# A change to a kernel

A Trainium2 kernel in Tile for eight cores. Each change is traced through the code before it is run; then its result is given, and at the end why.

## The inputs

From the reference program:

~~~python
kernel_name = 'mk_xattn_ffn_d1_seqx_r4_490dae'
~~~

The reference program's inputs, by name, type and shape, before any split over the cores:

~~~text
x: bfloat16 [2, 1024, 256]
ctx_1024: bfloat16 [2, 77, 256]
L0_xattn_W_attn: bfloat16 [256, 768]
L0_xattn_b_attn: bfloat16 [768]
L0_xattn_W_proj: bfloat16 [256, 256]
L0_xattn_b_proj: bfloat16 [256]
L0_ffn_W_fc: bfloat16 [1024, 256]
L0_ffn_ln_w: bfloat16 [1024]
L0_ffn_ln_b: bfloat16 [1024]
L0_ffn_W_proj: bfloat16 [256, 1024]
~~~

## The kernel

This version passes the check below.

~~~python
from contextlib import ExitStack
from concourse import bass, mybir
BF = mybir.dt.bfloat16
F32 = mybir.dt.float32
I32 = mybir.dt.int32
AL = mybir.AluOpType
AF = mybir.ActivationFunctionType
AX = mybir.AxisListType
EXT = 80
NK = 9
NEG = -1e30
UNITS = [[[0, 1], [2, 3, 4]], [[0, 1], [2, 3], [4, 5], [6, 7, 8]]]
def input_shard_spec():
    return {"x": ("core_a", None, None), "ctx_1024": ("core_a", None, None)}
def kernel(tc, ins, outs):
    nc = tc.nc
    with ExitStack() as es:
        Kern(tc, nc, ins, outs[0], es).run()
class Kern:
    def __init__(self, tc, nc, ins, out, es):
        self.tc, self.nc, self.ins, self.out = tc, nc, ins, out
        self.cp = es.enter_context(tc.sbuf_pool(name="const", bufs=1))
        self.wk = es.enter_context(tc.sbuf_pool(name="work", bufs=3))
        self.pp = es.enter_context(tc.sbuf_pool(name="pt", bufs=4))
        self.ps_s = es.enter_context(tc.psum_pool(name="ps_s", bufs=3))
        self.ps_a = es.enter_context(tc.psum_pool(name="ps_a", bufs=1))
        self.ps_m = es.enter_context(tc.psum_pool(name="ps_m", bufs=1))
    def ct(self, shape, dt, name):
        return self.cp.tile(shape, dt, name=name)
    def pm(self):
        return self.ps_m.tile([128, 512], F32, name="pm")
    def loads(self):
        nc, ins, ct = self.nc, self.ins, self.ct
        x, ctx, b_attn = ins["x"], ins["ctx_1024"], ins["L0_xattn_b_attn"]
        w_proj = ins["L0_xattn_W_proj"]
        self.xt = ct([128, 8, 256], BF, "xt")
        xv = x[0].rearrange("(t p) d -> p t d", p=128)
        def xl(eng, t2):
            eng.dma_start(out=self.xt[:, 2 * t2:2 * t2 + 2, :], in_=xv[:, 2 * t2:2 * t2 + 2, :])
        self.wa = ct([128, 2, 768], BF, "wa")
        self.brow = ct([4, 128], BF, "brow")
        self.ctxs = ct([77, 256], BF, "ctxs")
        self.bvv = ct([128, 3, 256], BF, "bvv")
        self.wTf = ct([128, 2, 1024], BF, "wTf")
        self.wTo = ct([128, 8, 256], BF, "wTo")
        self.wp = ct([128, 4, 256], BF, "wp")
        self.lnr = ct([16, 128], BF, "lnr")
        self.ones_f = ct([1, 2], F32, "ones_f")
        nc.vector.memset(self.ones_f[:], 0.0)
        dmy = ct([1, 2], F32, "dmy")
        nc.scalar.activation(out=dmy[:], in_=self.ones_f[:], func=AF.Exp)
        self.wrm = ct([128, 512], BF, "wrm")
        nc.vector.memset(self.wrm[:], 0.0)
        xl(nc.sync, 0)
        nc.scalar.dma_start(out=self.brow[:], in_=b_attn[0:512].rearrange("(t p) -> t p", p=128))
        xl(nc.sync, 1)
        nc.scalar.dma_start(out=self.ctxs[:], in_=ctx[0])
        nc.sync.dma_start(out=self.wa[:], in_=ins["L0_xattn_W_attn"].rearrange("(k p) c -> p k c", p=128))
        xl(nc.scalar, 2)
        nc.sync.dma_start(out=self.bvv[:], in_=b_attn[512:768].rearrange("(o q c) -> o q c", o=1, q=1).broadcast_to([128, 3, 256]))
        xl(nc.scalar, 3)
        nc.sync.dma_start(out=self.lnr[0:8, :], in_=ins["L0_ffn_ln_w"].rearrange("(t p) -> t p", p=128))
        nc.sync.dma_start(out=self.lnr[8:16, :], in_=ins["L0_ffn_ln_b"].rearrange("(t p) -> t p", p=128))
        nc.sync.dma_start_transpose(out=self.wTo[:], in_=ins["L0_ffn_W_proj"][:, :])
        nc.sync.dma_start_transpose(out=self.wTf[:], in_=ins["L0_ffn_W_fc"][:, :])
        nc.vector.memset(self.wp[:].rearrange("p a b -> p (a b)").bitcast(F32), 0.0)
        wpv = w_proj.rearrange("(g h r) d -> h r g d", g=4, h=4, r=16)
        for h in range(4):
            nc.sync.dma_start(out=self.wp[32 * h:32 * h + 16, :, :], in_=wpv[h])
        nc.sync.dma_start(out=self.wp[16:17, 0, :], in_=ins["L0_xattn_b_proj"].rearrange("(o c) -> o c", o=1))
    def consts(self):
        nc, ct = self.nc, self.ct
        IS = self.IS = ct([128, 160], BF, "IS")
        self.ident = IS[:, 0:128]
        V = self.V = ct([128, NK, 16, 32], BF, "V")
        self.Vi = V[:].rearrange("p k h c -> p (k h c)").bitcast(I32)
        pidx = ct([128, 1], I32, "pidx")
        nc.gpsimd.iota(pidx[:], pattern=[[0, 1]], base=0, channel_multiplier=1)
        nc.gpsimd.memset(IS[:, 0:128], 1.0)
        nc.gpsimd.affine_select(out=IS[:, 0:128], in_=IS[:, 0:128], pattern=[[1, 128]], compare_op=AL.is_equal, fill=0.0, base=0, channel_multiplier=-1)
        xi = ct([128, 212], F32, "xi")
        nc.gpsimd.iota(xi[:].rearrange("p (a b) -> p a b", b=4), pattern=[[1, 53], [0, 4]], base=-21, channel_multiplier=0, allow_small_or_imprecise_dtypes=True)
        ii = ct([128, 2, 32], F32, "ii")
        nc.gpsimd.iota(ii[:], pattern=[[0, 2], [1, 32]], base=0, channel_multiplier=0, allow_small_or_imprecise_dtypes=True)
        self.mhalf = ct([128, 2], F32, "mhalf")
        nc.gpsimd.memset(self.mhalf[:], -0.5)
        rowm = self.rowm = ct([128, 2], F32, "rowm")
        nc.gpsimd.memset(rowm[:], 1.0)
        nc.gpsimd.affine_select(out=rowm[:, 0:1], in_=rowm[:, 0:1], pattern=[[0, 1]], compare_op=AL.is_ge, fill=0.0, base=-80, channel_multiplier=1)
        nc.gpsimd.affine_select(out=rowm[:, 1:2], in_=rowm[:, 1:2], pattern=[[0, 1]], compare_op=AL.is_ge, fill=0.0, base=76, channel_multiplier=-1)
        self.onec0 = ct([128, 1], F32, "onec0")
        nc.gpsimd.tensor_tensor(out=self.onec0[:], in0=rowm[:, 0:1], in1=rowm[:, 1:2], op=AL.add)
        nc.gpsimd.memset(self.Vi[:, 512:1536], 0x3F803F80)
        j = self.j = nc.gpsimd.partition_id() % 4
        nc.gpsimd.tensor_copy(out=IS[:, 128:160], in_=IS[:, 0:128].rearrange("p (g u) -> p g u", u=4)[:, :, bass.ds(j, 1)])
        self.xnT = ct([128, 2, 1152], BF, "xnT")
        self.KT = ct([128, 2, 1152], BF, "KT")
        nc.vector.memset(self.xnT[:, :, 0:EXT], 0.0)
        nc.vector.memset(self.xnT[:, :, 1104:1152], 0.0)
        nc.vector.memset(self.KT[:, :, 64:EXT], 0.0)
        nc.vector.memset(self.KT[:, :, 1104:1152], 0.0)
        nc.vector.memset(self.KT[:, :, 592:640], 0.0)
        nc.vector.memset(self.xnT[:, :, 592:640], 0.0)
        self.onesf = ct([128, 1], F32, "onesf")
        nc.vector.memset(self.onesf[:], 1.0)
        self.ones = ct([128, 128], BF, "ones")
        nc.vector.memset(self.ones[:], 1.0)
        c32i = ct([128, 2], I32, "c32i")
        nc.vector.tensor_single_scalar(c32i[:, 0:1], pidx[:], 31, op=AL.bitwise_and)
        nc.vector.tensor_scalar(out=c32i[:, 1:2], in0=pidx[:], scalar1=4, scalar2=1, op0=AL.logical_shift_right, op1=AL.bitwise_and)
        cf = ct([128, 4], F32, "cf")
        nc.vector.tensor_copy(out=cf[:, 1:2], in_=c32i[:, 0:1])
        nc.vector.tensor_copy(out=cf[:, 3:4], in_=c32i[:, 1:2])
        nc.vector.tensor_scalar(out=cf[:, 2:3], in0=cf[:, 3:4], scalar1=-1.0, scalar2=1.0, op0=AL.mult, op1=AL.add)
        self.lext = ct([128, 212], BF, "lext")
        nc.vector.tensor_scalar(out=self.lext[:], in0=xi[:], scalar1=cf[:, 1:2], scalar2=None, op0=AL.is_equal)
        self.LL = ct([128, 208], BF, "LL")
        nc.gpsimd.tensor_copy(out=self.LL[:], in_=self.lext[:, bass.ds(3 - j, 208)])
        self.cc = (cf, xi, ii)
    def consts_b(self):
        nc, ct = self.nc, self.ct
        cf, xi, ii = self.cc
        self.pmk = ct([128, 2, 128], BF, "pmk")
        nc.gpsimd.tensor_copy(out=self.pmk[:], in_=cf[:, 2:4].unsqueeze(2).broadcast_to([128, 2, 128]))
        self.R = ct([128, 2, 32], BF, "R")
        nc.gpsimd.tensor_scalar(out=self.R[:], in0=ii[:], scalar1=cf[:, 1:2], scalar2=NEG, op0=AL.is_le, op1=AL.mult)
    def consts2(self):
        nc = self.nc
        nc.gpsimd.tensor_copy(out=self.V[:, 0, :, 16:32], in_=self.onec0[:].unsqueeze(1).broadcast_to([128, 16, 16]))
        nc.gpsimd.memset(self.Vi[:, 1536:2304], 0x3F803F80)
    def consts3(self):
        nc = self.nc
        nc.vector.tensor_scalar(out=self.bvv[:, 0, :], in0=self.bvv[:, 0, :], scalar1=self.rowm[:, 0:1], scalar2=None, op0=AL.mult)
    def ln_stats(self, tp):
        nc = self.nc
        st = self.wk.tile([128, 2, 6], F32, name="st")
        mv = self.wk.tile([128, 2, 2], F32, name="mv")
        for q in range(2):
            nc.vector.bn_stats(out=st[:, q, :], in_=self.xt[:, 2 * tp + q, :])
        for q in range(2):
            nc.vector.bn_aggr(out=mv[:, q, :], in_=st[:, q, :])
        ve = self.wk.tile([128, 2], F32, name="ve")
        nc.vector.tensor_scalar_add(ve[:], mv[:, :, 1], 1e-5)
        rs = self.wk.tile([128, 2], F32, name="rs")
        nc.gpsimd.tensor_tensor(out=rs[:], in0=ve[:], in1=self.mhalf[:], op=AL.pow)
        self.lnd[tp] = (mv, rs)
    def slot(self):
        return self.ps_s.tile([128, 2, 512], F32, name="sps")
    def warm(self, n):
        t = self.pm()
        for _ in range(n):
            self.nc.tensor.matmul(t[:], lhsT=self.wrm[:, 0:128], rhs=self.wrm[:], start=True, stop=True)
    def T1(self, t, pt):
        nc = self.nc
        for hf in range(2):
            nc.tensor.matmul(pt[:, 160 * hf:160 * hf + 160], lhsT=self.xn[t // 2][t % 2][:, 128 * hf:128 * hf + 128], rhs=self.IS[:], start=True, stop=True, skip_group_check=True)
        ptv = pt[:, 0:320].rearrange("p (h c) -> p h c", h=2)
        nc.scalar.copy(out=self.xnT[:, :, EXT + 128 * t:EXT + 128 * t + 128], in_=ptv[:, :, 0:128])
        nc.scalar.copy(out=self.xqT[:, :, 32 * t:32 * t + 32], in_=ptv[:, :, 128:160])
    def ln_norm(self, tp, eng=None):
        mv, rs = self.lnd[tp]
        self.xn[tp] = []
        for q in range(2):
            xn = self.wk.tile([128, 256], BF, name="xn%d" % q)
            (eng or self.nc.vector).tensor_scalar(out=xn[:], in0=self.xt[:, 2 * tp + q, :], scalar1=mv[:, q, 0:1], scalar2=rs[:, q:q + 1], op0=AL.subtract, op1=AL.mult)
            self.xn[tp].append(xn)
    def ln_T(self, tp, split):
        self.ln_Tm(tp)
        self.ln_Te(tp, split)
    def ln_Tm(self, tp):
        nc = self.nc
        pt = self.slot()
        self.tpt = pt
        for q in range(2):
            for hf in range(2):
                nc.tensor.matmul(pt[:, q, 160 * hf:160 * hf + 160], lhsT=self.xn[tp][q][:, 128 * hf:128 * hf + 128], rhs=self.IS[:], start=True, stop=True, skip_group_check=True)
    def ln_Te(self, tp, split):
        nc = self.nc
        ptv = self.tpt[:, :, 0:320].rearrange("p q (h c) -> p q h c", h=2)
        c0 = EXT + 256 * tp
        xo = self.xnT[:, :, c0:c0 + 256].rearrange("p h (q c) -> p q h c", q=2)
        if split:
            for q in range(2):
                nc.scalar.copy(out=xo[:, q], in_=ptv[:, q, :, 0:128])
        else:
            nc.scalar.copy(out=xo, in_=ptv[:, :, :, 0:128])
        nc.scalar.copy(out=self.xqT[:, :, 64 * tp:64 * tp + 64].rearrange("p h (q c) -> p q h c", q=2), in_=ptv[:, :, :, 128:160])
    def k_proj(self, pk, n, hf, eng="act"):
        nc = self.nc
        for kd in range(2):
            nc.tensor.matmul(pk, lhsT=self.wa[:, kd, 256 + 128 * hf:384 + 128 * hf], rhs=self.xnT[:, kd, EXT + 512 * n:EXT + 512 * n + 512], start=(kd == 0), stop=(kd == 1))
        if eng:
            self.k_ev(pk, n, hf, eng)
    def k_ev(self, pk, n, hf, eng):
        nc = self.nc
        o = self.KT[:, hf, EXT + 512 * n:EXT + 512 * n + 512]
        if eng == "act":
            nc.scalar.activation(out=o, in_=pk, func=AF.Identity, bias=self.bcol[:, 2 + hf:3 + hf])
        else:
            nc.vector.tensor_scalar(out=o, in0=pk, scalar1=self.bcol[:, 2 + hf:3 + hf], scalar2=None, op0=AL.add)
    def k_part(self, pk, n, hf, q):
        c0 = EXT + 512 * n + 256 * q
        for kd in range(2):
            self.nc.tensor.matmul(pk, lhsT=self.wa[:, kd, 256 + 128 * hf:384 + 128 * hf], rhs=self.xnT[:, kd, c0:c0 + 256], start=(kd == 0), stop=(kd == 1), skip_group_check=True)
    def k_pev(self, pk, n, hf, q, act=True):
        c0 = EXT + 512 * n + 256 * q
        if not act:
            self.nc.vector.tensor_scalar(out=self.KT[:, hf, c0:c0 + 256], in0=pk, scalar1=self.bcol[:, 2 + hf:3 + hf], scalar2=None, op0=AL.add)
            return
        self.nc.scalar.activation(out=self.KT[:, hf, c0:c0 + 256], in_=pk, func=AF.Identity, bias=self.bcol[:, 2 + hf:3 + hf])
    def q_mm(self, pq, n):
        nc = self.nc
        for hf in range(2):
            for kd in range(2):
                nc.tensor.matmul(pq[:, 128 * hf:128 * hf + 128], lhsT=self.wa[:, kd, 128 * hf:128 * hf + 128], rhs=self.xqT[:, kd, 128 * n:128 * n + 128], start=(kd == 0), stop=(kd == 1))
    def q_ev(self, pq, n, hf):
        self.nc.vector.scalar_tensor_tensor(out=self.QT[:, hf, :, 128 * n:128 * n + 128], in0=pq[:, 128 * hf:128 * hf + 128].unsqueeze(1).broadcast_to([128, 2, 128]),
                                            scalar=self.bcol[:, hf:hf + 1], in1=self.pmk[:], op0=AL.add, op1=AL.mult)
    def qk1(self):
        pq = self.pm()
        self.q_mm(pq, 1)
        self.q_ev(pq, 1, 0)
        self.q_ev(pq, 1, 1)
        sl = self.slot()
        self.k_proj(sl[:, 0, :], 1, 0, "dve")
    def k_m(self, n, hf, eng):
        self.k_proj(self.pm()[:], n, hf, eng)
    def v_mm(self, pv, ks):
        nc = self.nc
        for q, k in enumerate(ks):
            o = pv[:, 256 * q:256 * q + 256]
            for kd in range(2):
                nc.tensor.matmul(o, lhsT=self.xnT[:, kd, 128 * k:128 * k + 128], rhs=self.wa[:, kd, 512:768], start=(kd == 0), stop=(kd == 1 and k != 0), skip_group_check=True)
            if k == 0:
                nc.tensor.matmul(o, lhsT=self.IS[0:77, 0:128], rhs=self.ctxs[:], start=False, stop=True, skip_group_check=True)
    def v_ev(self, pv, ks, eng=None):
        n = len(ks)
        b0 = 0 if ks[0] == 0 else 1
        o = self.V[:, ks[0]:ks[0] + n, :, 0:16]
        i = pv[:, 0:256 * n].rearrange("p (t h c) -> p t h c", t=n, h=16)
        bb = self.bvv[:, b0:b0 + n, :].rearrange("p t (h c) -> p t h c", h=16)
        if eng is None:
            self.nc.vector.tensor_tensor(out=o, in0=i, in1=bb, op=AL.add)
        else:
            tmp = self.wk.tile([128, 2, 16, 16], F32, name="vtmp")
            self.nc.scalar.copy(out=tmp[:, 0:n], in_=i)
            self.nc.gpsimd.tensor_tensor(out=o, in0=tmp[:, 0:n], in1=bb, op=AL.add)
    def v_proj(self, ks):
        pv = self.pm()
        self.v_mm(pv, ks)
        self.v_ev(pv, ks)
    def kwin(self, s, k):
        lo, hi = 128 * s, 128 * s + 128
        i0 = 0 if k == 0 else 32 * k - 20
        return max(lo, i0), hi, i0
    def s_unit(self, s, g, ui):
        nc = self.nc
        u = UNITS[s][ui]
        hf = g // 2
        wins = [self.kwin(s, k) for k in u]
        offs, o = [], 0
        for a, b, _ in wins:
            offs.append(o)
            o += 2 * (b - a)
        sps = self.slot()
        for q, k in enumerate(u):
            a, b, i0 = wins[q]
            n = b - a
            ml, mh = max(a, i0), min(b, i0 + 32)
            for pi in range(2):
                r = (2 * g + pi) % 4
                rs_ = slice(32 * r, 32 * r + 32)
                ov = sps[:, pi, offs[q]:offs[q] + 2 * n].rearrange("p (h c) -> p h c", h=2)
                nc.tensor.matmul(ov, lhsT=self.KT[rs_, hf, 128 * k:128 * k + 128], rhs=self.QT[rs_, hf, :, a:b], start=(q == 0), stop=False, skip_group_check=True)
            if mh > ml:
                for pi in range(2):
                    r = (2 * g + pi) % 4
                    rs_ = slice(32 * r, 32 * r + 32)
                    ov = sps[:, pi, offs[q]:offs[q] + 2 * n].rearrange("p (h c) -> p h c", h=2)
                    LLs = self.LL[rs_, 0:128] if k == 0 else self.LL[rs_, 80:208]
                    nc.tensor.matmul(ov[:, :, ml - a:mh - a], lhsT=LLs, rhs=self.R[rs_, :, ml - i0:mh - i0], start=False, stop=False, skip_group_check=True)
        self.su[(s, g, ui)] = (sps, wins, offs, o)
    def exp_unit(self, s, g, ui):
        sps, wins, offs, o = self.su[(s, g, ui)]
        P = self.pp.tile([128, 2, 512], BF, name="P")
        self.nc.scalar.activation(out=P[:, :, 0:o], in_=sps[:, :, 0:o], func=AF.Exp, scale=0.25)
        self.pu[(s, g, ui)] = P
    def pv_unit(self, s, g, ui):
        nc = self.nc
        _, wins, offs, o = self.su[(s, g, ui)]
        P = self.pu[(s, g, ui)]
        u = UNITS[s][ui]
        kl = NK if s else 5
        if ui == 0 and (s or g == 0):
            self.acc[s] = self.ps_a.tile([128, 512], F32, name="acc")
        acc = self.acc[s]
        c0 = 0 if s else 128 * g
        for q, k in enumerate(u):
            a, b, i0 = wins[q]
            n = b - a
            for h in range(4):
                pi, par = h // 2, h % 2
                pv = P[:, pi, offs[q] + par * n:offs[q] + par * n + n]
                nc.tensor.matmul(acc[32 * h:32 * h + 32, c0 + a - 128 * s:c0 + b - 128 * s], lhsT=self.V[:, k, 4 * g + h, :], rhs=pv, start=(k == 0 and (s == 1 or g == 0)), stop=(k == kl - 1), skip_group_check=True, tile_position=(0, 32 * h))
    def norm(self, s, g):
        nc = self.nc
        acc, c0 = self.acc[s], 0 if s else 128 * g
        yq = self.wk.tile([128, 4, 32], F32, name="yq")
        nc.vector.transpose(out=yq[:].rearrange("p b c -> p (b c)"), in_=acc[:, c0:c0 + 128])
        rec = self.recs[:, s, g, :]
        nc.vector.reciprocal(out=rec, in_=yq[:, :, 16])
        yn = self.wk.tile([128, 4, 32], BF, name="yn")
        nc.vector.tensor_tensor(out=yn[:], in0=yq[:], in1=rec.unsqueeze(2).broadcast_to([128, 4, 32]), op=AL.mult)
        nc.vector.transpose(out=self.yT[:, s, g, :], in_=yn[:].rearrange("p b c -> p (b c)"))
    def wq_abs(self, w, wid):
        wf = w[:].rearrange("p a b -> p (a b)")
        ab = self.ct([128, 2048], BF, "wabs%d" % wid)
        self.nc.vector.tensor_single_scalar(ab[:].bitcast(I32), wf.bitcast(I32), 0x7FFF7FFF, op=AL.bitwise_and)
        return ab
    def wq_gamma(self, ab, wid):
        nc = self.nc
        pg = self.pm()
        for c in range(4):
            nc.tensor.matmul(pg[:], lhsT=self.ones[:], rhs=ab[:, 512 * c:512 * c + 512], start=(c == 0), stop=(c == 3))
        return pg
    def wq_red(self, pg, wid):
        nc = self.nc
        gs = self.ct([128, 1], F32, "gs%d" % wid)
        nc.vector.tensor_reduce(out=gs[:], in_=pg[:], axis=AX.X, op=AL.add)
        th = self.ct([128, 2], F32, "th%d" % wid)
        nc.vector.tensor_scalar(out=th[:, 0:1], in0=gs[:], scalar1=0.5 / (1024 * 256), scalar2=0.5e-6, op0=AL.mult, op1=AL.add)
        nc.vector.tensor_scalar(out=th[:, 1:2], in0=gs[:], scalar1=-0.5 / (1024 * 256), scalar2=-0.5e-6, op0=AL.mult, op1=AL.add)
        return th
    def wq_cmp(self, w, th, wid):
        nc = self.nc
        wf = w[:].rearrange("p a b -> p (a b)")
        qa = self.ct([128, 2048], BF, "qa%d" % wid)
        qb = self.ct([128, 2048], BF, "qb%d" % wid)
        nc.vector.tensor_scalar(out=qa[:], in0=wf, scalar1=th[:, 0:1], scalar2=None, op0=AL.is_gt)
        nc.vector.tensor_scalar(out=qb[:], in0=wf, scalar1=th[:, 1:2], scalar2=None, op0=AL.is_lt)
        return qa, qb
    def wq_sub(self, eng, q, out, lo, hi):
        eng.tensor_tensor(out=out[:].rearrange("p a b -> p (a b)")[:, lo:hi], in0=q[0][:, lo:hi], in1=q[1][:, lo:hi], op=AL.subtract)
    def lnw_cols(self, pl):
        nc = self.nc
        nc.tensor.matmul(pl, lhsT=self.lnr[:], rhs=self.IS[0:16, 0:16], start=True, stop=True, skip_group_check=True)
        self.lwb = self.ct([128, 16], F32, "lwb")
        nc.vector.tensor_copy(out=self.lwb[:], in_=pl)
        self.lbr = self.ct([128, 8, 128], BF, "lbr")
        nc.gpsimd.tensor_copy(out=self.lbr[:], in_=self.lwb[:, 8:16].unsqueeze(2).broadcast_to([128, 8, 128]))
    def wpr_scale(self, eng, hts):
        for ht in hts:
            eng.tensor_scalar(out=self.wpr[:, ht, 0:256], in0=self.wqT[:, ht, :], scalar1=self.lwb[:, ht:ht + 1], scalar2=None, op0=AL.mult)
    def wcol(self, i):
        nc = self.nc
        p = self.slot()[:, 0, :]
        for ht in range(8):
            l, r = (self.ones[:], self.wpr[:, ht, 0:256]) if i == 0 else (self.lbr[:, ht, :], self.wqT[:, ht, :])
            nc.tensor.matmul(p[:, 0:256], lhsT=l, rhs=r, start=(ht == 0), stop=(ht == 7))
        if i == 0:
            self.cneg = self.ct([128, 256], F32, "cneg")
            nc.vector.tensor_scalar(out=self.cneg[:], in0=p[:, 0:256], scalar1=-1.0, scalar2=None, op0=AL.mult)
        else:
            self.bW = self.ct([128, 256], F32, "bW")
            nc.vector.tensor_copy(out=self.bW[:], in_=p[:, 0:256])
    def post_a(self, s):
        nc = self.nc
        px = self.slot()[:, 0, :] if s else self.pm()
        self.px = getattr(self, "px", {})
        self.px[s] = px
        nc.tensor.matmul(px[:, 0:256], lhsT=self.ident, rhs=self.xown[:, s, :], start=True, stop=False, skip_group_check=True)
        for g in range(3):
            nc.tensor.matmul(px[:, 0:256], lhsT=self.yT[:, s, g, :], rhs=self.wp[:, g, :], start=False, stop=False, skip_group_check=True)
    def post_a2(self, s):
        nc = self.nc
        px = self.px[s]
        nc.tensor.matmul(px[:, 0:256], lhsT=self.yT[:, s, 3, :], rhs=self.wp[:, 3, :], start=False, stop=True, skip_group_check=True)
        st = self.wk.tile([128, 6], F32, name="st1")
        nc.vector.bn_stats(out=st[:], in_=px[:, 0:256])
        mv = self.wk.tile([128, 2], F32, name="mv1")
        nc.vector.bn_aggr(out=mv[:], in_=st[:])
        ve = self.wk.tile([128, 1], F32, name="ve1")
        nc.vector.tensor_scalar_add(ve[:], mv[:, 1:2], 1e-5)
        rs = self.wk.tile([128, 1], F32, name="rs1")
        nc.gpsimd.tensor_tensor(out=rs[:], in0=ve[:], in1=self.mhalf[:, 0:1], op=AL.pow)
        self.pa[s] = (mv, rs)
    def post_bx(self, s):
        nc = self.nc
        px = self.px[s]
        mv, rs = self.pa[s]
        xn = self.xn1[s] = self.wk.tile([128, 256], BF, name="xn1")
        nc.vector.tensor_scalar(out=xn[:], in0=px[:, 0:256], scalar1=mv[:, 0:1], scalar2=rs[:], op0=AL.subtract, op1=AL.mult)
    def post_b(self, s, act):
        nc = self.nc
        pt = px = self.px[s]
        xn = self.xn1[s]
        for hf in range(2):
            nc.tensor.matmul(pt[:, 256 + 128 * hf:384 + 128 * hf], lhsT=xn[:, 128 * hf:128 * hf + 128], rhs=self.ident, start=True, stop=True, skip_group_check=True)
        x2T = self.x2T[s]
        (nc.scalar.copy if act else nc.vector.tensor_copy)(out=x2T[:], in_=pt[:, 256:512].rearrange("p (h c) -> p h c", h=2))
    def post_bb(self, s, add):
        nc = self.nc
        xb, px = self.xb[s], self.px[s]
        if add:
            nc.vector.tensor_tensor(out=xb[:], in0=px[:, 0:256], in1=self.bW[:], op=AL.add)
        else:
            nc.vector.tensor_copy(out=xb[:], in_=px[:, 0:256])
    def post_bw(self, s):
        self.nc.vector.tensor_tensor(out=self.xb[s][:], in0=self.xb[s][:], in1=self.bW[:], op=AL.add)
    def post_c(self, s):
        nc = self.nc
        x2T = self.x2T[s]
        sl = self.slot()
        ph = [sl[:, 0, :], sl[:, 1, :]]
        for hb in range(2):
            for q in range(4):
                ht = hb * 4 + q
                for kd in range(2):
                    nc.tensor.matmul(ph[hb][:, 128 * q:128 * q + 128], lhsT=self.wqf[:, kd, 128 * ht:128 * ht + 128], rhs=x2T[:, kd, :], start=(kd == 0), stop=(kd == 1))
        self.ph[s] = ph
    def post_d(self, s):
        nc = self.nc
        gT = self.gT[s]
        for hb in range(2):
            nc.scalar.activation(out=gT[:, 4 * hb:4 * hb + 4, 0:128], in_=self.ph[s][hb].rearrange("p (a b) -> p a b", a=4), func=AF.Gelu)
    def post_e(self, s):
        nc = self.nc
        gT = self.gT[s]
        pg = (self.ps_a.tile([128, 512], F32, name="acc"))[:]
        po = self.slot()[:, 0, :]
        if s == 0:
            self.guard2(pg)
        for hb in range(2):
            for ht in range(4 * hb, 4 * hb + 4):
                nc.tensor.matmul(pg[:, 0:129], lhsT=gT[:, ht, 0:128], rhs=gT[:, ht, 0:129], start=(ht == 0), stop=(ht == 7), skip_group_check=True)
            for ht in range(4 * hb, 4 * hb + 4):
                nc.tensor.matmul(po[:, 0:256], lhsT=gT[:, ht, 0:128], rhs=self.wpr[:, ht, 0:256], start=(ht == 0), stop=(ht == 7))
        self.pe_[s] = (po, pg)
    def post_f(self, s, dst, mid=None):
        nc = self.nc
        po, pg = self.pe_[s]
        xb = self.xb[s]
        mu = self.wk.tile([128, 4], F32, name="mu")
        junk = self.wk.tile([128, 128], F32, name="junk")
        nc.vector.tensor_scalar(out=mu[:, 0:1], in0=pg[:, 128:129], scalar1=1.0 / 1024, scalar2=None, op0=AL.mult)
        nc.vector.tensor_tensor(out=mu[:, 2:3], in0=mu[:, 0:1], in1=mu[:, 0:1], op=AL.mult)
        nc.vector.scalar_tensor_tensor(out=junk[:], in0=pg[:, 0:128], scalar=1.0 / 1024, in1=self.ident, op0=AL.mult, op1=AL.mult, accum_out=mu[:, 1:2])
        nc.vector.tensor_scalar(out=mu[:, 3:4], in0=mu[:, 1:2], scalar1=mu[:, 2:3], scalar2=1e-5, op0=AL.subtract, op1=AL.add)
        rs2 = self.wk.tile([128, 1], F32, name="rs2")
        nc.gpsimd.tensor_tensor(out=rs2[:], in0=mu[:, 3:4], in1=self.mhalf[:, 0:1], op=AL.pow)
        if mid:
            mid()
        t1 = self.wk.tile([128, 256], F32, name="t1")
        nc.vector.scalar_tensor_tensor(out=t1[:], in0=self.cneg[:], scalar=mu[:, 0:1], in1=po[:, 0:256], op0=AL.mult, op1=AL.add)
        nc.vector.scalar_tensor_tensor(out=dst, in0=t1[:], scalar=rs2[:], in1=xb[:], op0=AL.mult, op1=AL.add)
    def guard(self):
        nc = self.nc
        rv = self.recs[:].rearrange("p a b c -> p (a b c)")
        lo = self.wk.tile([128, 32], BF, name="glo")
        ok = self.wk.tile([128, 32], BF, name="gok")
        okc = self.wk.tile([128, 1], F32, name="gokc")
        nc.vector.tensor_scalar(out=lo[:], in0=rv, scalar1=2.0 ** -60, scalar2=None, op0=AL.is_ge)
        nc.vector.scalar_tensor_tensor(out=ok[:], in0=rv, scalar=2.0 ** 60, in1=lo[:], op0=AL.is_le, op1=AL.mult, accum_out=okc[:])
        self.okc = okc
    def guard2(self, pg):
        self.nc.tensor.matmul(pg[0:1, 200:201], lhsT=self.okc[:], rhs=self.onesf[:], start=True, stop=True, skip_group_check=True)
        self.gpg = pg
    def guard3(self):
        nc = self.nc
        cnti = self.ct([1, 1], I32, "gcnti")
        nc.vector.tensor_copy(out=cnti[:], in_=self.gpg[0:1, 200:201])
        self.cnti = cnti
    def guard4(self):
        self.gv = self.nc.values_load(self.cnti[0:1, 0:1], min_val=0, max_val=4096)
    def slow(self, outt):
        nc, ct = self.nc, self.ct
        kq = ct([128, 4], F32, "s_kq")
        nc.gpsimd.iota(kq[:], pattern=[[1, 4]], base=80, channel_multiplier=4, allow_small_or_imprecise_dtypes=True)
        lim = ct([128, 2], F32, "s_lim")
        nc.gpsimd.tensor_copy(out=lim[:, 0:1], in_=kq[:, bass.ds(self.j, 1)])
        nc.gpsimd.tensor_single_scalar(lim[:, 1:2], lim[:, 0:1], 512.0, op=AL.add)
        kidx = ct([128, 1152], F32, "s_kidx")
        nc.gpsimd.iota(kidx[:], pattern=[[1, 1152]], base=0, channel_multiplier=0, allow_small_or_imprecise_dtypes=True)
        nc.gpsimd.memset(kidx[:, 77:80], 1e9)
        mask = ct([128, 2, 1152], BF, "s_mask")
        S = ct([128, 1152], F32, "s_S")
        P = ct([128, 1152], BF, "s_P")
        PT = ct([128, 9, 128], BF, "s_PT")
        PTf = PT[:].rearrange("p k q -> p (k q)")
        Y = ct([128, 32, 32], BF, "s_Y")
        sm = ct([128, 4], F32, "s_sm")
        QZ = ct([128, 2, 16, 128], BF, "s_QZ")
        nc.gpsimd.memset(QZ[:], 0.0)
        for i in range(8):
            r = slice(32 * (i % 4), 32 * (i % 4) + 32)
            for s in range(2):
                nc.gpsimd.tensor_copy(out=QZ[r, s, 2 * i:2 * i + 2, :], in_=self.QT[r, i // 4, :, 128 * s:128 * s + 128])
        for s in range(2):
            nc.vector.tensor_scalar(out=mask[:, s, :], in0=kidx[:], scalar1=lim[:, s:s + 1], scalar2=NEG, op0=AL.is_gt, op1=AL.mult)
        with self.tc.For_i(0, 32, 1) as e:
            self.slow_head(e, QZ[:].rearrange("p s e q -> p (s e) q"), mask, S, P, PT, PTf, Y, sm)
        for s in range(2):
            for g in range(4):
                ty = self.ps_a.tile([128, 512], F32, name="acc")
                nc.tensor.matmul(ty[:, 0:128], lhsT=Y[:, 16 * s + 4 * g:16 * s + 4 * g + 4, :].rearrange("p h c -> p (h c)"), rhs=self.ident, start=True, stop=True)
                nc.vector.tensor_copy(out=self.yT[:, s, g, :], in_=ty[:, 0:128])
            self.post_a(s)
            self.post_a2(s)
            self.post_bx(s)
            self.post_b(s, False)
            self.post_bb(s, True)
            self.post_c(s)
            self.post_d(s)
            if s == 0:
                self.post_e(0)
                self.post_f(0, outt)
    def slow_head(self, e, QZ, mask, S, P, PT, PTf, Y, sm):
        nc = self.nc
        sl, pm = self.slot(), self.pm()
        mk = mask[:, bass.ds(e // 16, 1), :].rearrange("p a b -> p (a b)")
        q = QZ[:, bass.ds(e, 1), :].rearrange("p a b -> p (a b)")
        for o, c0, n in ((sl[:, 0, :], 0, 512), (sl[:, 1, :], 512, 512), (pm[:, 0:128], 1024, 128)):
            nc.tensor.matmul(o, lhsT=q, rhs=self.KT[:, bass.ds((e // 8) % 2, 1), c0:c0 + n].rearrange("p a b -> p (a b)"), start=True, stop=True)
        nc.vector.tensor_tensor(out=S[:, 0:1024], in0=sl[:].rearrange("p a b -> p (a b)"), in1=mk[:, 0:1024], op=AL.add)
        nc.vector.tensor_tensor(out=S[:, 1024:1152], in0=pm[:, 0:128], in1=mk[:, 1024:1152], op=AL.add)
        nc.vector.tensor_reduce(out=sm[:, 0:1], in_=S[:], axis=AX.X, op=AL.max)
        nc.vector.tensor_single_scalar(sm[:, 1:2], sm[:, 0:1], -0.25, op=AL.mult)
        nc.scalar.activation(out=P[:], in_=S[:], func=AF.Exp, bias=sm[:, 1:2], scale=0.25)
        st, pt = self.slot(), self.pm()
        for k in range(NK):
            o = st[:, k // 4, 128 * (k % 4):128 * (k % 4) + 128] if k < 8 else pt[:, 0:128]
            nc.tensor.matmul(o, lhsT=P[:, 128 * k:128 * k + 128], rhs=self.ident, start=True, stop=True, skip_group_check=True)
        nc.vector.tensor_copy(out=PTf[:, 0:1024], in_=st[:].rearrange("p a b -> p (a b)"))
        nc.vector.tensor_copy(out=PTf[:, 1024:1152], in_=pt[:, 0:128])
        acc = self.ps_a.tile([128, 512], F32, name="acc")
        for k in range(NK):
            nc.tensor.matmul(acc[:, 0:32], lhsT=PT[:, k, :], rhs=self.V[:, k, bass.ds(e % 16, 1), :].rearrange("p a b -> p (a b)"), start=(k == 0), stop=(k == NK - 1))
        nc.vector.reciprocal(out=sm[:, 2:3], in_=acc[:, 16:17])
        nc.vector.tensor_scalar(out=Y[:, bass.ds(e, 1), :].rearrange("p a b -> p (a b)"), in0=acc[:, 0:32], scalar1=sm[:, 2:3], scalar2=None, op0=AL.mult)
    def run(self):
        tc, nc, ct = self.tc, self.nc, self.ct
        self.lnd, self.su, self.pu, self.xn = {}, {}, {}, {}
        self.pa, self.ph, self.pe_, self.xn1 = {}, {}, {}, {}
        outt = [ct([128, 256], BF, "outt%d" % s) for s in range(2)]
        recv = [ct([128, 8, 256], BF, "recv%d" % s) for s in range(2)]
        self.recs = ct([128, 2, 4, 4], F32, "recs")
        self.x2T = [ct([128, 2, 128], BF, "x2T%d" % s) for s in range(2)]
        self.xb = [ct([128, 256], F32, "xb%d" % s) for s in range(2)]
        self.gT = [ct([128, 8, 130], BF, "gT%d" % s) for s in range(2)]
        self.yT = ct([128, 2, 4, 128], BF, "yT")
        self.xqT = ct([128, 2, 256], BF, "xqT")
        self.QT = ct([128, 2, 2, 256], BF, "QT")
        self.bcol = ct([128, 4], F32, "bcol")
        self.wqf = ct([128, 2, 1024], BF, "wqf")
        self.wqT = ct([128, 8, 256], BF, "wqT")
        self.wpr = ct([128, 8, 256], BF, "wpr")
        self.acc = {}
        self.xown = ct([128, 2, 256], BF, "xown")
        x = self.ins["x"]
        with tc.manual_schedule():
            self.loads()
            self.consts()
            self.warm(11)
            pb = self.ps_a.tile([128, 512], F32, name="acc")
            nc.tensor.matmul(pb[:, 0:4], lhsT=self.brow[:], rhs=self.IS[0:4, 0:4], start=True, stop=True, skip_group_check=True)
            for hf in range(2):
                nc.tensor.matmul(pb[:, 64 + 77 * hf:64 + 77 * hf + 77], lhsT=self.ctxs[:, 128 * hf:128 * hf + 128], rhs=self.IS[0:77, 0:77], start=True, stop=True, skip_group_check=True)
            nc.scalar.copy(out=self.bcol[:], in_=pb[:, 0:4])
            nc.scalar.copy(out=self.KT[:, :, 0:77], in_=pb[:, 64:218].rearrange("p (h c) -> p h c", h=2))
            self.ln_stats(0)
            nc.gpsimd.memset(self.Vi[:, 0:512], 0x3F803F80)
            self.ln_stats(1)
            self.ln_norm(0)
            self.ln_norm(1)
            self.consts_b()
            self.consts2()
            self.ln_stats(2)
            self.ln_T(0, True)
            self.ln_T(1, True)
            pq = self.pm()
            ksl = self.slot()
            self.q_mm(pq, 0)
            self.k_part(ksl[:, 0, 0:256], 0, 0, 0)
            self.k_part(ksl[:, 1, 0:256], 0, 1, 0)
            self.q_ev(pq, 0, 0)
            self.k_pev(ksl[:, 0, 0:256], 0, 0, 0)
            self.k_pev(ksl[:, 1, 0:256], 0, 1, 0)
            self.q_ev(pq, 0, 1)
            self.lnw_cols(pb[:, 256:272])
            def S(g, u):
                self.s_unit(0, g, u)
            def E(g, u):
                self.exp_unit(0, g, u)
            def PV(g, u):
                self.pv_unit(0, g, u)
            S(0, 0)
            E(0, 0)
            S(1, 0)
            E(1, 0)
            kt = self.pm()
            self.k_part(kt[:, 0:256], 0, 0, 1)
            self.k_part(kt[:, 256:512], 0, 1, 1)
            self.consts3()
            self.ln_norm(2)
            self.k_pev(kt[:, 0:256], 0, 0, 1, False)
            self.k_pev(kt[:, 256:512], 0, 1, 1, False)
            v01 = self.ps_a.tile([128, 512], F32, name="acc")
            self.v_mm(v01, [0, 1])
            self.v_ev(v01, [0, 1])
            self.ln_stats(3)
            S(2, 0)
            E(2, 0)
            self.ln_Tm(2)
            S(3, 0)
            self.ln_Te(2, False)
            PV(0, 0)
            PV(1, 0)
            v23 = self.pm()
            self.v_mm(v23, [2, 3])
            self.v_ev(v23, [2, 3])
            self.ln_norm(3)
            E(3, 0)
            S(0, 1)
            S(1, 1)
            E(0, 1)
            PV(2, 0)
            PV(3, 0)
            v45 = self.pm()
            self.v_mm(v45, [4, 5])
            self.v_ev(v45, [4, 5])
            self.ln_Tm(3)
            E(1, 1)
            self.ln_Te(3, False)
            S(2, 1)
            S(3, 1)
            E(2, 1)
            PV(0, 1)
            PV(1, 1)
            self.norm(0, 0)
            self.norm(0, 1)
            batches = [[(0, 2 * e, u), (0, 2 * e + 1, u)] for u in range(2) for e in range(2)] + [[(1, g, 2 * e), (1, g, 2 * e + 1)] for g in range(4) for e in range(2)]
            fill = {}
            def at(i, f, *a):
                fill.setdefault(i, []).append((f, a))
            def k1():
                sl = self.slot()
                self.k_proj(sl[:, 0, :], 1, 0, None)
                self.k_proj(sl[:, 1, :], 1, 1, None)
                self.k_ev(sl[:, 0, :], 1, 0, "dve")
                self.k_ev(sl[:, 1, :], 1, 1, "act")
            def q1():
                pq = self.pm()
                self.q_mm(pq, 1)
                self.q_ev(pq, 1, 0)
                self.q_ev(pq, 1, 1)
            def v1():
                sl = self.slot()
                self.v_mm(sl[:, 0, :], [6, 7])
                self.v_mm(sl[:, 1, :], [8])
                self.v_ev(sl[:, 0, :], [6, 7])
                self.v_ev(sl[:, 1, :], [8])
            W = {0: self.wTo, 1: self.wTf}
            O = {0: self.wqT, 1: self.wqf}
            ab, gs, th = {}, {}, {}
            pgm, th, qq = {}, {}, {}
            def absw(i):
                pgm[i] = self.wq_abs(W[i], i)
            def gam(i):
                pgm[i] = self.wq_gamma(pgm[i], i)
            def red(i):
                th[i] = self.wq_red(pgm[i], i)
            def cmp(i):
                qq[i] = self.wq_cmp(W[i], th[i], i)
            def sub(i, eng, lo, hi):
                self.wq_sub(eng, qq[i], O[i], lo, hi)
            def k1e():
                sl = self.slot()
                self.k_proj(sl[:, 0, :], 1, 0, None)
                self.k_proj(sl[:, 1, :], 1, 1, None)
                self.k_ev(sl[:, 0, :], 1, 0, "dve")
                self.k_ev(sl[:, 1, :], 1, 1, "dve")
            def pre():
                for s_ in range(2):
                    nc.gpsimd.memset(self.gT[s_][:, :, 128:130], 1.0)
                nc.gpsimd.dma_start(out=self.xown[:], in_=x[0].rearrange("(s p u) d -> p s u d", s=2, u=4)[:, :, bass.ds(self.j, 1), :])
            q1()
            pre()
            E(3, 1)
            absw(0)
            at(3, k1e)
            at(3, gam, 0)
            at(4, v1)
            at(4, red, 0)
            at(4, absw, 1)
            at(5, gam, 1)
            at(5, cmp, 0)
            at(6, red, 1)
            at(6, sub, 0, nc.vector, 0, 2048)
            at(6, self.wpr_scale, nc.gpsimd, range(3))
            at(7, self.post_a, 0)
            at(7, cmp, 1)
            at(8, self.post_a2, 0)
            at(8, self.wpr_scale, nc.gpsimd, range(3, 8))
            at(8, sub, 1, nc.vector, 0, 2048)
            at(9, self.wcol, 1)
            at(9, self.post_bx, 0)
            n = len(batches)
            for b in range(3, n):
                if b + 1 < n:
                    self.s_unit(*batches[b + 1][0])
                    self.s_unit(*batches[b + 1][1])
                    self.exp_unit(*batches[b + 1][0])
                for q in range(2):
                    self.pv_unit(*batches[b][q])
                for s, g, u in batches[b]:
                    if u == len(UNITS[s]) - 1:
                        self.norm(s, g)
                for f, a in fill.get(b, []):
                    f(*a)
                if b + 1 < n:
                    self.exp_unit(*batches[b + 1][1])
            outv = self.out.rearrange("b (s p u) d -> s b p u d", s=2, u=4)
            def store(s):
                for b in range(2):
                    eng = nc.sync if b == 0 else nc.scalar
                    eng.dma_start(out=outv[s, b], in_=recv[s][:, 4 * b:4 * b + 4, :])
            self.post_b(0, False)
            self.post_bb(0, False)
            self.post_a(1)
            self.post_c(0)
            self.post_d(0)
            self.guard()
            self.post_a2(1)
            self.wcol(0)
            self.post_bx(1)
            self.post_e(0)
            self.post_b(1, True)
            self.post_bw(0)
            self.post_f(0, outt[0][:], self.guard3)
            self.guard4()
            self.post_c(1)
            self.post_d(1)
            self.post_bb(1, True)
            with tc.If(self.gv < 4096, preferred_fallthrough_block=False):
                self.slow(outt[0][:])
            with tc.collective(replica_groups=[list(range(8))], shared_outs=[recv[0][:], recv[1][:]], sems=2) as cc:
                i0 = cc.remote_dma_broadcast_einops(recv[0][:], outt[0][:], remote_sem=cc.sems[0], repeat="R p f -> S p R f")
                self.post_e(1)
                self.post_f(1, outt[1][:])
                i1 = cc.remote_dma_broadcast_einops(recv[1][:], outt[1][:], remote_sem=cc.sems[1], repeat="R p f -> S p R f")
                cc.wait_inc(cc.sems[0], i0, acquire=[recv[0][:]])
                store(0)
                cc.wait_inc(cc.sems[1], i1, acquire=[recv[1][:]])
                store(1)
~~~

## The check

Each version is built for the chip and then run in the instruction-level simulator with its race detector on. The run must end, and the outputs must be finite and agree with the reference within bounds. A version can fail by a data race, a semaphore race, a deadlock, NaN or inf, wrong values, a read of memory that it has not written, or a refusal by the build. The simulator fills memory that was never written with NaN and refuses most reads of bytes that still belong to an earlier tile. Tile gives a tile its slot at its first write; tiles of one tag take their slots in the order in which the code first writes them, while other ready work may be reordered; a deadlock over slots is found when the kernel is built.

## Change 1, to the kernel above

~~~diff
--- before.py
+++ after.py
@@ -103,6 +103,8 @@
         nc.vector.memset(self.xnT[:, :, 592:640], 0.0)
         self.onesf = ct([128, 1], F32, "onesf")
         nc.vector.memset(self.onesf[:], 1.0)
+        self.q32 = ct([128, 128], F32, "q32")
+        nc.vector.memset(self.q32[:], 1.0 / 32.0)
         self.ones = ct([128, 128], BF, "ones")
         nc.vector.memset(self.ones[:], 1.0)
         c32i = ct([128, 2], I32, "c32i")
@@ -130,7 +132,7 @@
         nc.gpsimd.memset(self.Vi[:, 1536:2304], 0x3F803F80)
     def consts3(self):
         nc = self.nc
-        nc.vector.tensor_scalar(out=self.bvv[:, 0, :], in0=self.bvv[:, 0, :], scalar1=self.rowm[:, 0:1], scalar2=None, op0=AL.mult)
+        nc.gpsimd.tensor_scalar(out=self.bvv[:, 0, :], in0=self.bvv[:, 0, :], scalar1=self.rowm[:, 0:1], scalar2=None, op0=AL.mult)
     def ln_stats(self, tp):
         nc = self.nc
         st = self.wk.tile([128, 2, 6], F32, name="st")
@@ -177,6 +179,9 @@
     def ln_Te(self, tp, split):
         nc = self.nc
         ptv = self.tpt[:, :, 0:320].rearrange("p q (h c) -> p q h c", h=2)
+        xqo = self.xqT[:, :, 64 * tp:64 * tp + 64].rearrange("p h (q c) -> p q h c", q=2)
+        if tp == 3:
+            nc.scalar.copy(out=xqo, in_=ptv[:, :, :, 128:160])
         c0 = EXT + 256 * tp
         xo = self.xnT[:, :, c0:c0 + 256].rearrange("p h (q c) -> p q h c", q=2)
         if split:
@@ -184,7 +189,8 @@
                 nc.scalar.copy(out=xo[:, q], in_=ptv[:, q, :, 0:128])
         else:
             nc.scalar.copy(out=xo, in_=ptv[:, :, :, 0:128])
-        nc.scalar.copy(out=self.xqT[:, :, 64 * tp:64 * tp + 64].rearrange("p h (q c) -> p q h c", q=2), in_=ptv[:, :, :, 128:160])
+        if tp != 3:
+            nc.scalar.copy(out=xqo, in_=ptv[:, :, :, 128:160])
     def k_proj(self, pk, n, hf, eng="act"):
         nc = self.nc
         for kd in range(2):
@@ -321,26 +327,26 @@
         nc = self.nc
         pg = self.pm()
         for c in range(4):
-            nc.tensor.matmul(pg[:], lhsT=self.ones[:], rhs=ab[:, 512 * c:512 * c + 512], start=(c == 0), stop=(c == 3))
+            nc.tensor.matmul(pg[32 * c:32 * c + 32, :], lhsT=self.ones[:, 0:32], rhs=ab[:, 512 * c:512 * c + 512], start=True, stop=True, tile_position=(0, 32 * c))
         return pg
     def wq_red(self, pg, wid):
-        nc = self.nc
         gs = self.ct([128, 1], F32, "gs%d" % wid)
-        nc.vector.tensor_reduce(out=gs[:], in_=pg[:], axis=AX.X, op=AL.add)
+        self.nc.vector.tensor_reduce(out=gs[:], in_=pg[:], axis=AX.X, op=AL.add)
+        return gs
+    def wq_thr(self, gs, wid):
+        nc = self.nc
+        p2 = self.pm()
+        nc.tensor.matmul(p2[:, 0:1], lhsT=self.q32[:], rhs=gs[:], start=True, stop=True)
         th = self.ct([128, 2], F32, "th%d" % wid)
-        nc.vector.tensor_scalar(out=th[:, 0:1], in0=gs[:], scalar1=0.5 / (1024 * 256), scalar2=0.5e-6, op0=AL.mult, op1=AL.add)
-        nc.vector.tensor_scalar(out=th[:, 1:2], in0=gs[:], scalar1=-0.5 / (1024 * 256), scalar2=-0.5e-6, op0=AL.mult, op1=AL.add)
+        nc.vector.tensor_scalar(out=th[:, 0:1], in0=p2[:, 0:1], scalar1=1.0 / (1024 * 256), scalar2=1e-6, op0=AL.mult, op1=AL.add)
+        nc.vector.reciprocal(out=th[:, 1:2], in_=th[:, 0:1])
         return th
-    def wq_cmp(self, w, th, wid):
-        nc = self.nc
-        wf = w[:].rearrange("p a b -> p (a b)")
-        qa = self.ct([128, 2048], BF, "qa%d" % wid)
-        qb = self.ct([128, 2048], BF, "qb%d" % wid)
-        nc.vector.tensor_scalar(out=qa[:], in0=wf, scalar1=th[:, 0:1], scalar2=None, op0=AL.is_gt)
-        nc.vector.tensor_scalar(out=qb[:], in0=wf, scalar1=th[:, 1:2], scalar2=None, op0=AL.is_lt)
-        return qa, qb
-    def wq_sub(self, eng, q, out, lo, hi):
-        eng.tensor_tensor(out=out[:].rearrange("p a b -> p (a b)")[:, lo:hi], in0=q[0][:, lo:hi], in1=q[1][:, lo:hi], op=AL.subtract)
+    def wq_t1(self, w, th, wid):
+        t = self.ct([128, 2048], mybir.dt.int16, "qi%d" % wid)
+        self.nc.vector.tensor_scalar(out=t[:], in0=w[:].rearrange("p a b -> p (a b)"), scalar1=th[:, 1:2], scalar2=-1.0, op0=AL.mult, op1=AL.max)
+        return t
+    def wq_t2(self, t, out):
+        self.nc.vector.tensor_single_scalar(out[:].rearrange("p a b -> p (a b)"), t[:], 1.0, op=AL.min)
     def lnw_cols(self, pl):
         nc = self.nc
         nc.tensor.matmul(pl, lhsT=self.lnr[:], rhs=self.IS[0:16, 0:16], start=True, stop=True, skip_group_check=True)
@@ -350,7 +356,7 @@
         nc.gpsimd.tensor_copy(out=self.lbr[:], in_=self.lwb[:, 8:16].unsqueeze(2).broadcast_to([128, 8, 128]))
     def wpr_scale(self, eng, hts):
         for ht in hts:
-            eng.tensor_scalar(out=self.wpr[:, ht, 0:256], in0=self.wqT[:, ht, :], scalar1=self.lwb[:, ht:ht + 1], scalar2=None, op0=AL.mult)
+            eng.tensor_scalar(out=self.wpr[:, ht, 0:256], in0=self.qi0[:, 256 * ht:256 * ht + 256], scalar1=1.0, scalar2=self.lwb[:, ht:ht + 1], op0=AL.min, op1=AL.mult)
     def wcol(self, i):
         nc = self.nc
         p = self.slot()[:, 0, :]
@@ -392,7 +398,8 @@
         nc.vector.tensor_scalar(out=xn[:], in0=px[:, 0:256], scalar1=mv[:, 0:1], scalar2=rs[:], op0=AL.subtract, op1=AL.mult)
     def post_b(self, s, act):
         nc = self.nc
-        pt = px = self.px[s]
+        px = self.px[s]
+        pt = px if s else self.pm()
         xn = self.xn1[s]
         for hf in range(2):
             nc.tensor.matmul(pt[:, 256 + 128 * hf:384 + 128 * hf], lhsT=xn[:, 128 * hf:128 * hf + 128], rhs=self.ident, start=True, stop=True, skip_group_check=True)
@@ -593,6 +600,12 @@
                 self.exp_unit(0, g, u)
             def PV(g, u):
                 self.pv_unit(0, g, u)
+            def q1():
+                pq = self.pm()
+                self.q_mm(pq, 1)
+                self.q_ev(pq, 1, 0)
+                self.q_ev(pq, 1, 1)
+            self.consts3()
             S(0, 0)
             E(0, 0)
             S(1, 0)
@@ -600,14 +613,13 @@
             kt = self.pm()
             self.k_part(kt[:, 0:256], 0, 0, 1)
             self.k_part(kt[:, 256:512], 0, 1, 1)
-            self.consts3()
             self.ln_norm(2)
-            self.k_pev(kt[:, 0:256], 0, 0, 1, False)
-            self.k_pev(kt[:, 256:512], 0, 1, 1, False)
+            self.ln_stats(3)
             v01 = self.ps_a.tile([128, 512], F32, name="acc")
             self.v_mm(v01, [0, 1])
             self.v_ev(v01, [0, 1])
-            self.ln_stats(3)
+            self.k_pev(kt[:, 0:256], 0, 0, 1, False)
+            self.k_pev(kt[:, 256:512], 0, 1, 1, False)
             S(2, 0)
             E(2, 0)
             self.ln_Tm(2)
@@ -615,25 +627,26 @@
             self.ln_Te(2, False)
             PV(0, 0)
             PV(1, 0)
+            self.ln_norm(3)
+            E(3, 0)
             v23 = self.pm()
             self.v_mm(v23, [2, 3])
             self.v_ev(v23, [2, 3])
-            self.ln_norm(3)
-            E(3, 0)
+            self.ln_Tm(3)
+            self.ln_Te(3, False)
             S(0, 1)
             S(1, 1)
             E(0, 1)
             PV(2, 0)
             PV(3, 0)
+            E(1, 1)
+            q1()
+            S(2, 1)
+            S(3, 1)
+            E(2, 1)
             v45 = self.pm()
             self.v_mm(v45, [4, 5])
             self.v_ev(v45, [4, 5])
-            self.ln_Tm(3)
-            E(1, 1)
-            self.ln_Te(3, False)
-            S(2, 1)
-            S(3, 1)
-            E(2, 1)
             PV(0, 1)
             PV(1, 1)
             self.norm(0, 0)
@@ -642,17 +655,6 @@
             fill = {}
             def at(i, f, *a):
                 fill.setdefault(i, []).append((f, a))
-            def k1():
-                sl = self.slot()
-                self.k_proj(sl[:, 0, :], 1, 0, None)
-                self.k_proj(sl[:, 1, :], 1, 1, None)
-                self.k_ev(sl[:, 0, :], 1, 0, "dve")
-                self.k_ev(sl[:, 1, :], 1, 1, "act")
-            def q1():
-                pq = self.pm()
-                self.q_mm(pq, 1)
-                self.q_ev(pq, 1, 0)
-                self.q_ev(pq, 1, 1)
             def v1():
                 sl = self.slot()
                 self.v_mm(sl[:, 0, :], [6, 7])
@@ -668,42 +670,48 @@
             def gam(i):
                 pgm[i] = self.wq_gamma(pgm[i], i)
             def red(i):
-                th[i] = self.wq_red(pgm[i], i)
-            def cmp(i):
-                qq[i] = self.wq_cmp(W[i], th[i], i)
-            def sub(i, eng, lo, hi):
-                self.wq_sub(eng, qq[i], O[i], lo, hi)
-            def k1e():
-                sl = self.slot()
-                self.k_proj(sl[:, 0, :], 1, 0, None)
-                self.k_proj(sl[:, 1, :], 1, 1, None)
-                self.k_ev(sl[:, 0, :], 1, 0, "dve")
-                self.k_ev(sl[:, 1, :], 1, 1, "dve")
+                pgm[i] = self.wq_red(pgm[i], i)
+            def thr(i):
+                th[i] = self.wq_thr(pgm[i], i)
+            def t1(i):
+                qq[i] = self.wq_t1(W[i], th[i], i)
+                if i == 0:
+                    self.qi0 = qq[i]
+            def t2(i):
+                self.wq_t2(qq[i], O[i])
+            def k1h(hf):
+                t = self.pm()[:] if hf == 0 else self.slot()[:, 0, :]
+                self.k_proj(t, 1, hf, None)
+                self.k_ev(t, 1, hf, "dve")
             def pre():
                 for s_ in range(2):
                     nc.gpsimd.memset(self.gT[s_][:, :, 128:130], 1.0)
                 nc.gpsimd.dma_start(out=self.xown[:], in_=x[0].rearrange("(s p u) d -> p s u d", s=2, u=4)[:, :, bass.ds(self.j, 1), :])
-            q1()
             pre()
             E(3, 1)
-            absw(0)
-            at(3, k1e)
-            at(3, gam, 0)
+            at(3, k1h, 0)
+            at(4, absw, 0)
             at(4, v1)
-            at(4, red, 0)
-            at(4, absw, 1)
-            at(5, gam, 1)
-            at(5, cmp, 0)
-            at(6, red, 1)
-            at(6, sub, 0, nc.vector, 0, 2048)
-            at(6, self.wpr_scale, nc.gpsimd, range(3))
+            at(5, gam, 0)
+            at(5, red, 0)
+            at(6, thr, 0)
+            at(6, t1, 0)
+            at(6, t2, 0)
+            at(6, k1h, 1)
+            at(6, self.wpr_scale, nc.gpsimd, range(2))
             at(7, self.post_a, 0)
-            at(7, cmp, 1)
-            at(8, self.post_a2, 0)
-            at(8, self.wpr_scale, nc.gpsimd, range(3, 8))
-            at(8, sub, 1, nc.vector, 0, 2048)
-            at(9, self.wcol, 1)
-            at(9, self.post_bx, 0)
+            at(7, self.post_a2, 0)
+            at(8, self.post_bx, 0)
+            at(8, self.post_bb, 0, False)
+            at(8, absw, 1)
+            at(8, self.wcol, 1)
+            at(8, self.wpr_scale, nc.gpsimd, range(2, 6))
+            at(9, gam, 1)
+            at(9, red, 1)
+            at(9, self.wpr_scale, nc.vector, range(6, 8))
+            at(10, thr, 1)
+            at(10, t1, 1)
+            at(10, t2, 1)
             n = len(batches)
             for b in range(3, n):
                 if b + 1 < n:
@@ -724,8 +732,7 @@
                 for b in range(2):
                     eng = nc.sync if b == 0 else nc.scalar
                     eng.dma_start(out=outv[s, b], in_=recv[s][:, 4 * b:4 * b + 4, :])
-            self.post_b(0, False)
-            self.post_bb(0, False)
+            self.post_b(0, True)
             self.post_a(1)
             self.post_c(0)
             self.post_d(0)
~~~

### Trace

1. Hunks in order.
- `consts`: new `q32` [128,128] F32, 512 B per partition.
- `consts3`: now on gpsimd, called before `S(0, 0)`.
- `ln_Te`: for `tp == 3` the `xqT` copy comes first.
- `wq_gamma`: four 32-column tiles of one `pm` bank. `wq_red` returns `gs`; new `wq_thr` takes a second `pm`.
- `wq_t1`/`wq_t2`: int16 `qi0`, `qi1` replace `qa`/`qb`/`wq_sub`.
- `wpr_scale`: reads `self.qi0`.
- `post_b`: `pt = px if s else self.pm()`, tag "pm", one slot.
- `run`: q1, v23, v45, `ln_Tm(3)`, `ln_stats(3)` moved; `k1h` halves; new fill table; `post_bb(0)` moved to batch 8.

2. `q32` and gamma. Quadrant c holds the column sums of chunk c on all its 32 partitions: `pg[32 * c:32 * c + 32, :]` with `tile_position=(0, 32 * c)`. The output start partition matches the column tile, as the Trainium skill's TensorE page requires. Each quadrant uses `start=True`; the PSUM page puts the zero region at bank × written quadrants, so the four do not clear one another. `gs[p]` is then chunk c's total. Does the second matmul give the full total? Sum over 128 partitions of gs/32 gives 32/32 of each of four chunks. Yes. `th0 = total/262144 + 1e-6`, and `th1` is its reciprocal. The old thresholds were ±half of that, so rounding w·th1 to an integer and clamping at ±1 gives the same ternary values, apart from points at the edge.

3. Types. `t1` writes int16 from max(w·r, -1); `t2` takes min with 1 into bf16. All operands are SBUF. `wpr_scale` on gpsimd reads `self.qi0`, set in `t1(0)` at batch 6, before `at(6, self.wpr_scale, ...)`. The name exists before its first use. Space shrinks: four 4 KiB tiles leave, two 4 KiB tiles and 512 B come.

4. `consts3` earlier on gpsimd: `bvv` arrives by DMA in `loads`, `rowm` is made in `consts`; `v_ev(v01)` reads after it in program order. The dependency is tracked across engines. Closed.

5. K, Q and V order. Batches 4 to 11 are s=1, two per g. Batch 5 is `(1,0,2),(1,0,3)`, whose s_units are issued at the start of b=4 and need KT half 0, n=1: `at(3, k1h, 0)` precedes. Half 1 is first needed with n=1 by batch 9, issued at b=8; `at(6, k1h, 1)` precedes. `q1` needs `xqT` columns 128..255, written by `ln_Te(2)` and `ln_Te(3)`, both earlier. `v45` precedes `PV(0,1)`, the first use of chunk 4.

6. `ps_s`, three slots. The first writes run ksl, S00, S10, S20, T2, S30, T3, S01, S11, S21, S31. S30 reuses S10 (E(1,0) done), T3 reuses S20 (E(2,0) done), S01 reuses T2 (`ln_Te(2)` done), S11 reuses S30 (E(3,0) done), S21 reuses T3 (`ln_Te(3)` done), S31 reuses S01 (E(0,1) done). In the loop each fill list takes at most one slot. The `P` pool has four: E(0,1) follows PV(0,0), and E(3,1) follows PV(3,0). Closed. `ps_a`: pb is last read in `lnw_cols`, then v01, then acc. In order.

7. "pm" in the main path, one slot. kt is read by `k_pev` before v23's first write. Then q1, v45, k1h(0) at 3, gamma at 5 read by `red`, thr at 6. `post_a(0)` takes pm at 7; its readers are `post_a2`, `post_bx` at 8, and `post_bb(0, False)` at 8. gamma(1) at 9 follows the last of these. thr(1) at 10 follows `red(1)`. Then `post_b(0, True)` takes a new pm, and `px[0]` has no later reader here. Closed: the moved `post_bb` makes room.

8. Is `post_b` called elsewhere with s=0? Yes, in `slow`: `self.post_a(s)`, `self.post_a2(s)`, `self.post_bx(s)`, `self.post_b(s, False)`, `self.post_bb(s, True)`. This order was not edited. At s=0:
- `post_a(0)`: `px = ... self.pm()`, and the identity matmul writes it first, so it holds the only pm slot.
- `post_bx(0)` reads px and writes xn.
- `post_b(0, False)`: `pt = ... self.pm()`. Its first write is the transposing matmul into `pt[:, 256:384]`. The slot must come from px.
- `post_bb(0, True)` reads `px[:, 0:256]` afterwards, so px cannot be released before it.

9. Can the order on the queues save it? PE: the `pt` matmul needs the release of px, hence the Vector add in `post_bb`. Vector: with `act` False the copy into `x2T` is `nc.vector.tensor_copy` from pt, written ahead of the add. The copy waits for the matmul, the matmul for the add, and the add stands behind the copy on the same in-order engine. That is a cycle under written order. The body lies inside `with tc.manual_schedule():`, whose name says that written order is kept; its code is not printed. With free reordering, the add, which needs only px and `bW`, could be hoisted and break the cycle; that is the one escape.

10. Does the branch being untaken help? `tc.If(self.gv < 4096, ...)` is a runtime test, but its instructions are traced and scheduled at build, where slot deadlocks are found. For s=1, `pt = px`, so only s=0 is affected.

11. Remaining places. `wcol(1)` at 8 reads `wqT` (t2 at 6) and `lbr`. `wcol(0)` runs after the loop, once all eight `wpr` rows have been scaled by batch 9. `wqf` is written at 10, before `post_c(0)`. `xb[0]` is written at 8, then `post_bw(0)` adds `bW`. No fault in these.

12. Weighing. The arithmetic, the moved producers and the main path's slots all hold. The one fault is the slow path at s=0: a second tile of a one-slot PSUM tag is first written while the earlier tile still has a later reader, with Vector queue order closing the cycle. The forecast is a slot deadlock reported at build, before any value is computed.

Verdict before the run: it deadlocks (chance of passing: 5 in 100).

### Result

The version deadlocked.

~~~text
concourse.bass_interp.DeadlockException: Deadlock detected!
Tile pm_1243 (needed by I-1244, InstMatmult from kernel.py::405) is waiting for a slot of tag 'pm' (without tag= or offset=, a tile's tag is its name) of pool 'ps_m' (bufs=1); all of that tag's slots are held by pm_1227.
If the tiles on a line above must be live at the same time, raise bufs= for their tag or give some of them another tag.
Core 0, ins I-1245, InstMatmult from kernel.py::405 deadlocked waiting for instruction I-1244, InstMatmult from kernel.py::405 to start in instruction I-1245
Core 0, ins I-1246, InstTensorCopy from kernel.py::407 deadlocked waiting for instruction I-1245, InstMatmult from kernel.py::405 to complete in instruction I-1246
Core 0, ins I-1246, InstTensorCopy from kernel.py::407 deadlocked waiting for instruction I-1244, InstMatmult from kernel.py::405 to complete in instruction I-1246
Core 0, ins I-1247, InstTensorTensor from kernel.py::412 deadlocked waiting for instruction I-1246, InstTensorCopy from kernel.py::407 to start in instruction I-1247
Core 0, ins I-1249, InstMatmult from kernel.py::426 deadlocked waiting for instruction I-1246, InstTensorCopy from kernel.py::407 to complete in instruction I-1249
Core 0, ins I-1249, InstMatmult from kernel.py::426 deadlocked waiting for instruction I-1245, InstMatmult from kernel.py::405 to start in instruction I-1249
Core 0, ins I-1250, InstMatmult from kernel.py::426 deadlocked waiting for instruction I-1246, InstTensorCopy from kernel.py::407 to complete in instruction I-1250
Core 0, ins I-1250, InstMatmult from kernel.py::426 deadlocked waiting for instruction I-1249, InstMatmult from kernel.py::426 to start in instruction I-1250
Core 0, ins I-1251, InstMatmult from kernel.py::426 deadlocked waiting for instruction I-1
~~~

## Trying a fix

Steps 8 and 9 found this: `pm_1227` is `px[0]`, `pm_1243` is `pt` in `slow`; I-1244 and I-1245 are its matmuls, I-1246 the copy, I-1247 the add in `post_bb` that must free the slot. Reading `px` before `post_b` breaks the cycle.

~~~diff
--- before.py
+++ after.py
@@ -515,6 +515,6 @@
             self.post_a2(s)
             self.post_bx(s)
+            self.post_bb(s, True)
             self.post_b(s, False)
-            self.post_bb(s, True)
             self.post_c(s)
             self.post_d(s)
~~~

In `slow` at s=0 the add becomes the last reader of `px[0]` and comes before the first write of `pt`, so one pm slot suffices. `bW` exists from batch 8, and at s=1 the transposes write only columns 256 to 511 of the same bank. No tile is added. The remaining risk is a hidden value fault: the int16 conversion must round to nearest, which no printed line proves. The main path's slots recount cleanly. Chance of passing: 85 in 100.

The patched version passed the check.

The pass confirms that with the add ahead of `post_b` the build finds slots for every tile, and the outputs agree with the reference, so no value fault showed from the int16 conversion; the patched version was not run on a chip. The patch cures the fault for the check. In both passes of `slow` the add now precedes the transposes, and no line of change 1 is given up. The main path needs no such mending.

## Why change 1 failed

The rule comes from the message: tiles of one tag that must be live together need as many slots, so with one slot the earlier tile's last reader has to come before the later tile's first write. Before change 1, `pt = px = self.px[s]` protected `slow`: the transposes wrote other columns of the tile already held, and `post_bb` could follow them.

On a chip. The build stops while the instructions are being ordered, so no program exists and nothing reaches a chip.

The trace in hindsight. The forecast before the first run was right. Step 8 decided it, by finding the second caller of `post_b`, and step 9 traced the ring.

Step 6 is false in "The first writes run ksl": `self.ln_T(0, True)` and `self.ln_T(1, True)` take slots before ksl. With three slots, S00 then reuses T0, S10 reuses T1 and S20 reuses ksl; the later reuses listed there still hold.

Step 9 left open whether the add could be hoisted, since the code of `manual_schedule` is not printed. The message settles it: the add waits for the copy to start. The patched version supports the conclusions of steps 6 and 7 that the main path's slots suffice, as those lines are unchanged in it.

To carry over. When a helper is changed to take another tile of a tag, check in every caller, rarely taken branches included, that a slot can come free for the new tile's first write. If all slots are held, the last reader of one of the earlier tiles must not have to wait for that write.
